# A change to a kernel

A Trainium2 kernel in Tile for eight cores. Each change is traced through the code before it is run; then its result is given, and at the end why.

## The inputs

From the reference program:

~~~python
kernel_name = 'mk_xattn_ffn_d1_seqx_r4_b8bc81'
~~~

The reference program's inputs, by name, type and shape, before any split over the cores:

~~~text
x: bfloat16 [8, 112, 1024]
ctx_4096: bfloat16 [8, 375, 1024]
L0_xattn_Wq: bfloat16 [1024, 4096]
L0_xattn_Wk: bfloat16 [1024, 512]
L0_xattn_Wv: bfloat16 [1024, 512]
L0_xattn_Wo: bfloat16 [4096, 1024]
L0_ffn_gate_w: bfloat16 [1024, 8]
L0_ffn_up_w: bfloat16 [1024, 2048]
L0_ffn_down_w: bfloat16 [2048, 1024]
L0_ffn_fc1_w: bfloat16 [1024, 512]
L0_ffn_fc2_w: bfloat16 [512, 1024]
L0_ffn_expert_w: bfloat16 [512, 512]
L0_ffn_ln_gamma: bfloat16 [1024]
L0_ffn_ln_beta: bfloat16 [1024]
~~~

## The kernel

This version passes the check below.

~~~python
import contextlib
import ml_dtypes
import numpy as np
import concourse.bass as bass
import concourse.tile as tile
from concourse import mybir
from concourse.libnrt import (
    PhysicalAddress,
    TRN2_NUM_CORES_PER_NODE,
    get_dma_mask_from_physical,
    logical_to_physical_core_id,
)
from concourse.kernels.custom_comms.operand import DstId, remote_transfer
BF = mybir.dt.bfloat16
F32 = mybir.dt.float32
ACTF = mybir.ActivationFunctionType
ALU = mybir.AluOpType
AX = mybir.AxisListType
D = 1024
NT = 112
NC_ = 375
KV = NT + NC_
KVP = 512
H2 = NT // 2
EPS = 1e-5
XPAD = 384
LAP = XPAD - NC_
CN = ((128, 128, 128, KV - XPAD), (128, 128, NC_ - 256, NT))
CS = ((0, 128, 256, XPAD), (0, 128, 256, NC_))
def input_shard_spec():
    pair = ("core_a", "core_b")
    return {
        "x": (pair, None, None),
        "ctx_4096": (pair, None, None),
        "L0_xattn_Wq": (None, "hbm"),
        "L0_xattn_Wk": (None, "hbm"),
        "L0_xattn_Wv": (None, "hbm"),
        "L0_xattn_Wo": ("hbm", None),
    }
def _arm_info(arm):
    rank = arm.logical % 8
    first = arm.logical - rank
    phys = [
        logical_to_physical_core_id(
            (first + r) % TRN2_NUM_CORES_PER_NODE, arm.node_id_4, trn_type="TRN2"
        )
        for r in range(8)
    ]
    return rank, phys
def _engines(ps, pd, n=16):
    mask = get_dma_mask_from_physical(ps, pd)
    mine = [e for e in range(16) if mask >> e & 1][:n]
    return sum(1 << e for e in mine), len(mine)
def kernel(tc, ins, outs):
    nc = tc.nc
    x_in, ctx_in = ins["x"], ins["ctx_4096"]
    wq_in, wk_in, wv_in, wo_in = (ins["L0_xattn_" + n] for n in ("Wq", "Wk", "Wv", "Wo"))
    f = {n: ins["L0_ffn_" + n] for n in ("gate_w", "up_w", "down_w", "fc1_w", "fc2_w", "expert_w", "ln_gamma", "ln_beta")}
    out = outs[0]
    ET = mybir.EngineType
    ident_d = nc.inline_tensor(np.eye(128).astype(ml_dtypes.bfloat16), name="ident_table")
    nc.scalar.preload_act_table_set("natural_log_exp_and_others")
    with (
        tc.sbuf_pool(name="w", bufs=1) as wp,
        tc.sbuf_pool(name="work", bufs=2) as sp,
        tc.psum_pool(name="psc", bufs=2) as p_sc,
        tc.psum_pool(name="ppt", bufs=2) as p_pt,
        tc.psum_pool(name="pav", bufs=1) as p_av,
        tc.psum_pool(name="pmm", bufs=3) as p_mm,
        tc.tile_pool(name="dram", bufs=1, space=bass.MemoryType.DRAM) as dp,
    ):
        def pers(name, shape, dt=BF, tag=None):
            return wp.tile(shape, dt, name=name, tag=tag or name)
        ident = pers("ident", [128, 128])
        ones = pers("ones", [128, 128])
        onesm = pers("onesm", [128, 128])
        xin = pers("xin", [NT, 2, D])
        wkv = pers("wkv", [128, 2, 8, 256], tag="WKV")
        wk, wv = wkv[:, 0], wkv[:, 1]
        wq = [pers("wq0", [128, 8, 1024], tag="W1"), pers("wq1", [128, 8, 1024], tag="W2")]
        wo = [pers("wo0", [128, 16, 512]), pers("wo1", [128, 16, 512])]
        up = [pers("up0", [128, 8, 1024]), pers("up1", [128, 8, 1024])]
        hTb = [pers("hT0", [128, 8, XPAD], tag="HT0"), pers("hT1", [128, 8, XPAD])]
        ctxs = [(0, 128), (128, 128), (256, NC_ - 256)]
        hT = [[h[:, :, o + a:o + a + n] for a, n in ctxs] for h, o in zip(hTb, (0, LAP))]
        xT = pers("xT", [128, 8, 2, NT])
        q0 = pers("q0", [128, 2, 8, NT])
        q1 = pers("q1", [128, 2, 2, 8, H2])
        kT = [pers("kT_0", [128, 2, KV]), pers("kT_1", [128, 2, KV])]
        v = [pers("v_0", [128, 4, 256]), pers("v_1", [128, 4, 256])]
        a0 = pers("a0", [128, 16, NT])
        a1 = pers("a1", [128, 2, 2, 8, H2])
        part = [pers(f"part{t}", [128, 8, H2]) for t in range(2)]
        recv = [pers(f"recv{t}", [128, 8, H2]) for t in range(2)]
        own0 = pers("own0", [128, 8, H2], F32)
        probs = [pers(f"probs{i}", [128, KVP]) for i in range(6)]
        gamma = pers("gamma", [H2, D])
        beta = pers("beta", [H2, D])
        epst = pers("epst", [128, 1], F32)
        gate = pers("gate", [128, 8, 8])
        exw = pers("exw", [128, 4, 512])
        HALVES, WHOLE = [slice(0, 512), slice(512, D)], [slice(0, D)]
        groups = [(0, 0, H2, WHOLE), (1, 0, H2, HALVES)]
        gath = [[dp.tile([8, g[2], p.stop - p.start], BF, name=f"gath{i}{j}") for j, p in enumerate(g[3])]
                for i, g in enumerate(groups)]
        dma = nc.sync.dma_start
        wkr = wk_in.rearrange("(k p) n -> p k n", p=128)
        adma = nc.scalar.dma_start
        rows = ctx_in.rearrange("b s d -> (b s) d")
        def ctx_load(c):
            nc.sync.dma_start_transpose(out=hTb[0][:, :, c * 128:(c + 1) * 128], in_=rows[c * 128:(c + 1) * 128, :])
        ctx_load(0)
        adma(out=wk, in_=wkr)
        pid = nc.sync.partition_id()
        own = (pid & 1) * H2
        oth = H2 - own
        dma(out=xin[0:H2], in_=x_in[:, bass.ds(oth, H2), :].rearrange("b s d -> s b d"))
        dma(out=xin[H2:NT], in_=x_in[:, bass.ds(own, H2), :].rearrange("b s d -> s b d"))
        ctx_load(1)
        ctx_load(2)
        dma(out=ident[:], in_=ident_d[:])
        dma(out=wv, in_=wv_in.rearrange("(k p) n -> p k n", p=128))
        pid_a = nc.scalar.partition_id()
        wqv = wq_in.rearrange("(k p) n -> p k n", p=128)
        for i in range(4):
            dma(out=wq[0][:, :, i * 256:(i + 1) * 256], in_=wqv[:, :, i * 256:(i + 1) * 256])
        nc.sync.dma_start_transpose(out=hTb[1][:], in_=rows[2 * NC_ - XPAD:2 * NC_, :])
        nc.vector.memset(probs[0][:], 0.0)
        nc.gpsimd.memset(epst[:], EPS)
        nc.gpsimd.memset(ones[:], 1.0)
        nc.gpsimd.memset(onesm[:], 1.0 / D)
        for t in probs[1:]:
            nc.gpsimd.memset(t[:, KV:KVP], 0.0)
        mm = nc.tensor.matmul
        def rstd_of(mv, n):
            rstd = sp.tile([n, 1], F32, name="rstd", tag="rstd")
            nc.scalar.activation(rstd[:], mv[:, 1:2], ACTF.Ln, bias=epst[0:n], scale=1.0)
            nc.scalar.activation(rstd[:], rstd[:], ACTF.Exp, scale=-0.5)
            return rstd
        def aggr(st, n):
            mv = sp.tile([n, 2], F32, name="mv", tag="mv")
            nc.vector.bn_aggr(mv[:], st[:].rearrange("p a b -> p (a b)"))
            return mv
        xn, ln1 = [], {}
        def ln1_stats(b):
            st = sp.tile([NT, 2, 6], F32, name="st", tag="bnst")
            for i in range(2):
                nc.vector.bn_stats(st[:, i, :], xin[:, b, i * 512:(i + 1) * 512])
            ln1[b] = aggr(st, NT)
        def ln1_stats_act(b):
            junk = sp.tile([NT, D], BF, name="junk", tag="xn", bufs=3)
            sums = sp.tile([NT, 2], F32, name="sums", tag="sums")
            nc.scalar.activation(junk[:], xin[:, b, :], ACTF.Copy, accum_out=sums[:, 0:1])
            nc.scalar.activation(junk[:], xin[:, b, :], ACTF.Square, accum_out=sums[:, 1:2])
            mv = sp.tile([NT, 2], F32, name="mv", tag="mv")
            sq = sp.tile([NT, 1], F32, name="msq", tag="msq")
            nc.vector.tensor_scalar(mv[:], sums[:], 1.0 / D, None, op0=ALU.mult)
            nc.vector.tensor_tensor(sq[:], mv[:, 0:1], mv[:, 0:1], op=ALU.mult)
            nc.vector.tensor_tensor(mv[:, 1:2], mv[:, 1:2], sq[:], op=ALU.subtract)
            nc.vector.tensor_scalar(mv[:, 1:2], mv[:, 1:2], 0.0, None, op0=ALU.max)
            ln1[b] = mv
        def ln1_norm(b):
            mv = ln1[b]
            rstd = rstd_of(mv, NT)
            t = sp.tile([NT, D], BF, name=f"xn{b}", tag="xn", bufs=3)
            nc.vector.tensor_scalar(t[:], xin[:, b, :], mv[:, 0:1], rstd[:], op0=ALU.subtract, op1=ALU.mult)
            xn.append(t)
        evac_turn = [0]
        early = [True]
        def evac(dst, src):
            evac_turn[0] ^= 1
            if evac_turn[0] or early[0]:
                nc.scalar.copy(dst, src)
            else:
                nc.vector.tensor_copy(dst, src)
        def x_transpose(b):
            def go():
                ps = p_mm.tile([128, 8, 128], BF, name="tps", tag="mm")
                for k in range(8):
                    nc.tensor.transpose(ps[:, k, 0:NT], xn[b][:, k * 128:(k + 1) * 128], ident[0:NT, 0:NT])
                if b == 0:
                    nc.vector.tensor_copy(xT[:, :, b, :], ps[:, :, 0:NT])
                    nc.vector.tensor_copy(hTb[0][:, :, NC_:XPAD], ps[:, :, 0:LAP])
                else:
                    nc.scalar.copy(xT[:, :, b, :], ps[:, :, 0:NT])
            return go
        def k_ctx(b, c):
            def go():
                ps = p_mm.tile([128, 2, 128], F32, name="kps", tag="mm")
                n = ctxs[c][1]
                for h in range(2):
                    for k in range(8):
                        mm(ps[:, h, 0:n], wk[:, k, h * 128:(h + 1) * 128], hT[b][c][:, k, :], start=(k == 0), stop=(k == 7))
                evac(kT[b][:, :, c * 128:c * 128 + n], ps[:, :, 0:n])
            return go
        def k_x(h):
            def go():
                ps = p_mm.tile([128, 2, NT], F32, name="kxps", tag="mm")
                for k in range(8):
                    mm(ps[:].rearrange("p b n -> p (b n)"), wk[:, k, h * 128:(h + 1) * 128],
                       xT[:, k].rearrange("p b n -> p (b n)"), start=(k == 0), stop=(k == 7))
                nc.vector.tensor_copy(kT[0][:, h, NC_:KV], ps[:, 0, :])
                nc.scalar.copy(kT[1][:, h, NC_:KV], ps[:, 1, :])
            return go
        def v_proj(b, c):
            def go():
                ps = p_mm.tile([128, 512], F32, name="vps", tag="mm")
                n = CN[b][c]
                for k in range(8):
                    if c == 3:
                        lhs = xT[:, k, b, NT - n:NT]
                    elif b == 0:
                        lhs = hTb[0][:, k, c * 128:(c + 1) * 128]
                    else:
                        lhs = hT[b][c][:, k, :]
                    mm(ps[0:n, 0:256], lhs, wv[:, k, :], start=(k == 0), stop=(k == 7))
                evac(v[b][0:n, c, :], ps[0:n, 0:256])
            return go
        SC = float(1.0 / np.sqrt(128.0))
        def q_proj(kv, g):
            def go():
                ps = p_mm.tile([128, 2, 2, NT], F32, name="qps", tag="mm")
                for i in range(2):
                    for k in range(8):
                        mm(ps[:, i].rearrange("p b n -> p (b n)"), wq[kv][:, k, (g + i) * 128:(g + i + 1) * 128],
                           xT[:, k].rearrange("p b n -> p (b n)"), start=(k == 0), stop=(k == 7))
                nc.vector.tensor_scalar(q0[:, kv, g:g + 2, :], ps[:, :, 0, :], SC, None, op0=ALU.mult)
                nc.scalar.mul(
                    q1[:, kv, :, g:g + 2, :].rearrange("p t g n -> p g t n"),
                    ps[:, :, 1, :].rearrange("p g (t n) -> p g t n", t=2), SC)
            return go
        def q_early(g):
            def go():
                ps = p_mm.tile([128, 2, 168], F32, name="qps", tag="mm")
                for i in range(2):
                    for k in range(8):
                        mm(ps[:, i], wq[1][:, k, (g + i) * 128:(g + i + 1) * 128],
                           xT[:, k].rearrange("p b n -> p (b n)")[:, 0:168], start=(k == 0), stop=(k == 7))
                nc.vector.tensor_scalar(q0[:, 1, g:g + 2, :], ps[:, :, 0:NT], SC, None, op0=ALU.mult)
                nc.scalar.mul(q1[:, 1, 0, g:g + 2, :], ps[:, :, NT:168], SC)
            return go
        def q_late(g):
            def go():
                ps = p_mm.tile([128, 4, H2], F32, name="qps", tag="mm")
                for i in range(4):
                    for k in range(8):
                        mm(ps[:, i], wq[1][:, k, (g + i) * 128:(g + i + 1) * 128], xT[:, k, 1, H2:NT],
                           start=(k == 0), stop=(k == 7))
                nc.scalar.mul(q1[:, 1, 1, g:g + 4, :], ps[:], SC)
            return go
        chunks = []
        for kv in range(2):
            qf = q0[:, kv].rearrange("p g n -> p (g n)")
            af = a0[:, kv * 8:(kv + 1) * 8, :].rearrange("p g n -> p (g n)")
            for j in range(7):
                chunks.append((0, kv, 128, qf[:, j * 128:(j + 1) * 128], af[:, j * 128:(j + 1) * 128]))
        for js in (range(4), range(4, 7)):
            for kv in range(2):
                qf = q1[:, kv].rearrange("p t g n -> p (t g n)")
                af = a1[:, kv].rearrange("p t g n -> p (t g n)")
                for j in js:
                    chunks.append((1, kv, 128, qf[:, j * 128:(j + 1) * 128], af[:, j * 128:(j + 1) * 128]))
        NCH = len(chunks)
        state, sums_of = {}, {}
        def stage_s(i):
            b, kv, m, q, _ = chunks[i]
            ps = p_sc.tile([128, 512], F32, name="sps", tag="sc")
            mm(ps[0:m, 0:KV], q, kT[b][:, kv, :], start=True, stop=True)
            nm = sp.tile([128, 1], F32, name="nm", tag="nm", bufs=4)
            nc.vector.tensor_reduce(nm[0:m], ps[0:m, 0:KV], axis=AX.X, op=ALU.max, negate=True)
            pr = probs[i % 6]
            rs = sp.tile([128, 1], F32, name="rs", tag="rs", bufs=4)
            nc.scalar.activation(pr[0:m, 0:KV], ps[0:m, 0:KV], ACTF.Exp, bias=nm[0:m], scale=1.0, accum_out=rs[0:m])
            ri = sp.tile([128, 1], F32, name="ri", tag="ri", bufs=4)
            nc.vector.reciprocal(ri[0:m], rs[0:m])
            sums_of[i] = ri
            if b == 0:
                nc.vector.tensor_scalar(pr[:, 0:KV], pr[:, 0:KV], ri[:], None, op0=ALU.mult)
                pt = sp.tile([128, 4, 128], BF, name="ptd", tag="ptd", bufs=5)
                nc.sync.dma_start_transpose(out=pt[:], in_=pr[:])
                state[i] = pt
                return
            dg = sp.tile([128, 128], BF, name="dg", tag="dg", bufs=4)
            nc.vector.tensor_scalar(dg[0:m, 0:m], ident[0:m, 0:m], ri[0:m], None, op0=ALU.mult)
            state[i] = (pr, dg)
        def stage_t(i):
            b, kv, m, _, _ = chunks[i]
            pr, dg = state.pop(i)
            ps = p_pt.tile([128, 4, 128], F32, name="ptps", tag="pt")
            for c in range(4):
                mm(ps[:, c, 0:m], pr[0:m, CS[b][c]:CS[b][c] + 128], dg[0:m, 0:m], start=True, stop=True)
            pt = sp.tile([128, 4, 128], BF, name="pt", tag="pt", bufs=3)
            nc.scalar.copy(pt[:, :, 0:m], ps[:, :, 0:m])
            state[i] = pt
        def stage_v(i):
            b, kv, m, _, dst = chunks[i]
            pt = state.pop(i)
            pl, tg = (p_pt, "pt") if b == 0 else (p_av, "av")
            ps = pl.tile([128, 128], F32, name="avps", tag=tg)
            for c in range(4):
                n = CN[b][c]
                mm(ps[:, 0:m], v[b][0:n, c, kv * 128:(kv + 1) * 128], pt[0:n, c, 0:m], start=(c == 0), stop=(c == 3))
            if b == 0:
                nc.scalar.copy(dst, ps[:, 0:m])
            else:
                nc.vector.tensor_copy(dst, ps[:, 0:m])
        wo_t = {}
        def wo_both(c):
            def go():
                if c % 4 == 0:
                    wo_t[0] = p_mm.tile([128, 4, NT], F32, name="wops", tag="mm")
                ps = wo_t[0]
                for h in range(16):
                    mm(ps[:, c % 4, :], wo[c // 4][:, h, (c % 4) * 128:(c % 4 + 1) * 128], a0[:, h, :],
                       start=(h == 0), stop=False, skip_group_check=True)
                mm(ps[:, c % 4, H2:NT], xin[:, 0, c * 128:(c + 1) * 128], ident[0:NT, H2:NT],
                   start=False, stop=True, skip_group_check=True)
                if c % 4 == 3:
                    nc.vector.tensor_copy(part[0][:, c - 3:c + 1, :], ps[:, :, 0:H2])
                    nc.scalar.copy(own0[:, c - 3:c + 1, :], ps[:, :, H2:NT])
            return go
        def wo_peer(c):
            def go():
                if c == 0:
                    wo_t[1] = p_mm.tile([128, 8, H2], F32, name="wop", tag="mm")
                ps = wo_t[1]
                for h in range(16):
                    mm(ps[:, c, :], wo[c // 4][:, h, (c % 4) * 128:(c % 4 + 1) * 128], a1[:, h // 8, 0, h % 8, :],
                       start=(h == 0), stop=(h == 15))
                if c == 7:
                    evac(part[1][:], ps[:])
            return go
        ffn = {0: {}, 1: {}}
        ffw = {}
        def wo_own(c):
            def go():
                if c == 0:
                    wo_t[2] = p_mm.tile([128, 8, H2], F32, name="woo", tag="mm")
                ps = wo_t[2]
                for h in range(16):
                    mm(ps[:, c, :], wo[c // 4][:, h, (c % 4) * 128:(c % 4 + 1) * 128], a1[:, h // 8, 1, h % 8, :],
                       start=(h == 0), stop=False)
                mm(ps[:, c, :], xin[:, 1, c * 128:(c + 1) * 128], ident[0:NT, H2:NT], start=False, stop=True)
                if c == 7:
                    S = ffn[1]
                    S["x2"] = sp.tile([128, 8, H2], BF, name="x2", tag="x2")
                    S["sq"] = sp.tile([128, 8, H2], BF, name="sq", tag="sq")
                    nc.vector.tensor_tensor(S["x2"][:], ps[:], recv[1][:], op=ALU.add)
                    nc.vector.tensor_tensor(S["sq"][:], S["x2"][:], S["x2"][:], op=ALU.mult)
            return go
        def x2_first():
            S = ffn[0]
            S["x2"] = sp.tile([128, 8, H2], BF, name="x2", tag="x2")
            S["sq"] = sp.tile([128, 8, H2], BF, name="sq", tag="sq")
            nc.gpsimd.tensor_tensor(S["x2"][:], own0[:], recv[0][:], op=ALU.add)
            nc.vector.tensor_tensor(S["sq"][:], S["x2"][:], S["x2"][:], op=ALU.mult)
        def ln2(t):
            S = ffn[t]
            def go():
                ps = p_mm.tile([128, 2, H2], F32, name="lnps", tag="mm")
                for i, s in enumerate((S["x2"], S["sq"])):
                    for k in range(8):
                        mm(ps[:, i, :], onesm[:], s[:, k, :], start=(k == 0), stop=(k == 7))
                mean = sp.tile([128, H2], F32, name="mean", tag="mean")
                var = sp.tile([128, H2], F32, name="var", tag="var")
                yc = sp.tile([128, 8, H2], F32, name="yc", tag="yc", bufs=1)
                nc.vector.tensor_copy(mean[:], ps[:, 0, :])
                nc.vector.tensor_tensor(var[:], mean[:], mean[:], op=ALU.mult)
                nc.vector.tensor_tensor(var[:], ps[:, 1, :], var[:], op=ALU.subtract)
                nc.vector.tensor_scalar(var[:], var[:], 0.0, None, op0=ALU.max)
                nc.scalar.activation(var[:], var[:], ACTF.Ln, bias=epst[:], scale=1.0)
                nc.scalar.activation(var[:], var[:], ACTF.Exp, scale=-0.5)
                nc.vector.tensor_tensor(yc[:], S["x2"][:], mean[:].unsqueeze(1).to_broadcast([128, 8, H2]), op=ALU.subtract)
                S["yT"] = sp.tile([128, 8, H2], BF, name="yT", tag="yT")
                nc.vector.tensor_tensor(S["yT"][:], yc[:], var[:].unsqueeze(1).to_broadcast([128, 8, H2]), op=ALU.mult)
            return go
        tail = [{} for _ in groups]
        def x2_rows(gi):
            t, lo, n, _ = groups[gi]
            G = tail[gi]
            def unit(i):
                def go():
                    if "xb" not in G:
                        G["xb"] = sp.tile([n, D], BF, name="xb", tag="xn", bufs=3)
                    ps = p_sc.tile([n, 512], F32, name="x2ps", tag="sc")
                    for c in range(4):
                        mm(ps[:, c * 128:(c + 1) * 128], ffn[t]["x2"][:, i * 4 + c, lo:lo + n], ident[:], start=True, stop=True)
                    nc.vector.tensor_tensor(G["xb"][:, HALVES[i]], ps[:], beta[0:n, HALVES[i]], op=ALU.add)
                return go
            return [unit(i) for i in range(2)]
        def ffn_units(t):
            S = ffn[t]
            def gate_u():
                ps = p_mm.tile([H2, 8], F32, name="gps", tag="mm")
                for k in range(8):
                    mm(ps[:], S["yT"][:, k, :], gate[:, k, :], start=(k == 0), stop=(k == 7))
                top = sp.tile([H2, 8], F32, name="top", tag="top")
                nc.vector.max(top[:], ps[:])
                rw = sp.tile([H2, 1], F32, name="rw", tag="rw")
                nc.vector.tensor_tensor(rw[:], top[:, 0:1], top[:, 1:2], op=ALU.add)
                dg = sp.tile([H2, H2], BF, name="rwd", tag="rwd")
                nc.vector.tensor_scalar(dg[:], ident[0:H2, 0:H2], rw[:], None, op0=ALU.mult)
                S["dg"] = dg
            def fc1_u():
                ps = p_mm.tile([128, 4, H2], F32, name="f1ps", tag="mm")
                for m in range(4):
                    for k in range(8):
                        mm(ps[:, m, :], ffw["fc1"][:, k, m * 128:(m + 1) * 128], S["yT"][:, k, :], start=(k == 0), stop=(k == 7))
                z = sp.tile([128, 4, H2], BF, name="z", tag="z")
                nc.scalar.copy(z[:], ps[:])
                S["z"] = z
            hid = S["hid"] = sp.tile([128, 16, H2], BF, name="hid", tag="hid")
            def up_u(j):
                def go():
                    ps = p_mm.tile([128, 4, H2], F32, name="ups", tag="mm")
                    for m in range(4):
                        for k in range(8):
                            lo = (j % 2) * 512 + m * 128
                            mm(ps[:, m, :], up[j // 2][:, k, lo:lo + 128], S["yT"][:, k, :],
                               start=(k == 0), stop=(k == 7))
                    r = sp.tile([128, 4, H2], BF, name="relu", tag="relu")
                    nc.scalar.activation(r[:], ps[:], ACTF.Relu)
                    nc.vector.tensor_tensor(hid[:, j * 4:(j + 1) * 4, :], r[:], r[:], op=ALU.mult)
                return go
            def bc_u():
                ps = p_mm.tile([128, H2], F32, name="bcps", tag="mm")
                mm(ps[:], ones[0:H2, :], S["dg"][:], start=True, stop=True)
                bc = sp.tile([128, H2], F32, name="bc", tag="bc")
                nc.vector.tensor_copy(bc[:], ps[:])
                S["bc"] = bc
            def ex_u():
                ps = p_mm.tile([128, 4, H2], F32, name="exps", tag="mm")
                for m in range(4):
                    for k in range(4):
                        mm(ps[:, m, :], exw[:, k, m * 128:(m + 1) * 128], S["z"][:, k, :], start=(k == 0), stop=(k == 3))
                e = sp.tile([128, 4, H2], BF, name="ex", tag="ex")
                nc.vector.tensor_tensor(e[:], ps[:], S["bc"][:].unsqueeze(1).to_broadcast([128, 4, H2]), op=ALU.mult)
                S["ex"] = e
            return dict(gate=gate_u, fc1=fc1_u, up=[up_u(j) for j in range(4)], bc=bc_u, ex=ex_u)
        def tail_units(gi):
            t, lo, n, _ = groups[gi]
            S, G = ffn[t], tail[gi]
            last = gi == len(groups) - 1
            pool, tag = (p_sc, "sc") if gi == 1 else (p_pt, "pt")
            def down_u(c):
                def go():
                    q = c // 2
                    if c % 2 == 0 or last and c == 7:
                        G["dps"] = p_mm.tile([128, 2, n], F32, name="dps", tag="mm")
                    ps = G["dps"]
                    for i in range(16):
                        mm(ps[:, c % 2, :], ffw[f"down{c // 4}"][:, i, (c % 4) * 128:(c % 4 + 1) * 128], S["hid"][:, i, lo:lo + n],
                           start=(i == 0), stop=False)
                    for i in range(4):
                        mm(ps[:, c % 2, :], ffw["fc2"][:, i, c * 128:(c + 1) * 128], S["ex"][:, i, lo:lo + n], start=False, stop=(i == 3))
                    if last and c >= 6:
                        if c == 6:
                            G["sT", q] = sp.tile([128, 2, n], BF, name="sT", tag="sT", bufs=4)
                            nc.scalar.copy(G["sT", q][:, 0, :], ps[:, 0, :])
                        else:
                            nc.vector.tensor_copy(G["sT", q][:, 1, :], ps[:, 1, :])
                    elif c % 2:
                        sT = sp.tile([128, 2, n], BF, name="sT", tag="sT", bufs=4)
                        nc.scalar.copy(sT[:], ps[:])
                        G["sT", q] = sT
                return go
            if last:
                where = [(0, 512), (512, 384), (896, 128)]
            else:
                where = [(0, 512), (512, 512)]
            def back_u(j):
                c0, w = where[j]
                def go():
                    if j == 0:
                        G["st"] = sp.tile([n, len(where), 6], F32, name="fst", tag=f"fst{gi}")
                    pl, tg = (p_av, "av") if last and j == 2 else (pool, tag)
                    ps = G["fin", j] = pl.tile([n, 512], F32, name="finps", tag=tg)
                    for c in range(c0 // 128, (c0 + w) // 128):
                        mm(ps[:, c * 128 - c0:(c + 1) * 128 - c0], G["sT", c // 2][:, c % 2, :], ident[:], start=True, stop=True)
                    nc.vector.bn_stats(G["st"][:, j, :], ps[:, 0:w])
                return go
            def fin_u():
                mv = aggr(G["st"], n)
                rstd = rstd_of(mv, n)
                nmr = sp.tile([n, 1], F32, name="nmr", tag="nmr")
                u = sp.tile([n, D], BF, name="u", tag="nrm")
                r = G["res"] = sp.tile([n, D], BF, name="res", tag="res")
                if last:
                    lo, hi = HALVES
                    ngm = sp.tile([n, 1], F32, name="ngm", tag="ngm")
                    nc.vector.tensor_scalar(ngm[:], mv[:, 0:1], -1.0, None, op0=ALU.mult)
                    nc.vector.scalar_tensor_tensor(u[:, lo], G["fin", 0][:], mv[:, 0:1], gamma[0:n, lo], op0=ALU.subtract, op1=ALU.mult)
                    nc.scalar.activation(nmr[:], ngm[:], ACTF.Identity, scale=rstd[:])
                    for j in (1, 2):
                        c0, w = where[j]
                        nc.scalar.activation(u[:, c0:c0 + w], G["fin", j][:, 0:w], ACTF.Identity, bias=nmr[:], scale=rstd[:])
                    nc.vector.tensor_scalar(u[:, lo], u[:, lo], rstd[:], None, op0=ALU.mult)
                    nc.vector.tensor_tensor(r[:, lo], u[:, lo], G["xb"][:, lo], op=ALU.add)
                    nc.vector.tensor_tensor(u[:, hi], u[:, hi], gamma[0:n, hi], op=ALU.mult)
                    nc.vector.tensor_tensor(r[:, hi], u[:, hi], G["xb"][:, hi], op=ALU.add)
                else:
                    nc.vector.scalar_tensor_tensor(nmr[:], mv[:, 0:1], -1.0, rstd[:], op0=ALU.mult, op1=ALU.mult)
                    for i, h in enumerate(HALVES):
                        nc.scalar.activation(u[:, h], G["fin", i][:], ACTF.Identity, bias=nmr[:], scale=rstd[:])
                    for i, h in enumerate(HALVES):
                        e = nc.vector if i else nc.gpsimd
                        e.tensor_tensor(u[:, h], u[:, h], gamma[0:n, h], op=ALU.mult)
                        e.tensor_tensor(r[:, h], u[:, h], G["xb"][:, h], op=ALU.add)
            return [down_u(c) for c in range(8)], [back_u(j) for j in range(len(where))], fin_u
        GROUPS = [list(range(8))]
        POOL = [mybir.EngineType.Pool]
        NARMS = 4 * TRN2_NUM_CORES_PER_NODE
        coll = contextlib.ExitStack()
        cc = []
        def open_collective():
            cc.append(coll.enter_context(tc.collective(
                replica_groups=GROUPS, shared_outs=[r[:] for r in recv] + [g[:] for gt in gath for g in gt], sems=6)))
        def send_peer(t):
            tcc = cc[0]
            for arm in tc.SwitchCoreId(POOL, n=NARMS):
                rank, phys = _arm_info(arm)
                pd = phys[rank ^ 1]
                mask, n = _engines(phys[rank], pd)
                pa = PhysicalAddress.from_phys(pd)
                tcc.remote_dma_fused([remote_transfer(
                    dst_ids=[DstId(rid=arm.pa.rid, pnc=pa.pnc)], dma_engine_mask=mask,
                    remote_sem=tcc.sems[t].sem, src=part[t][:].rearrange("p a b -> p (a b)"),
                    dst=recv[t][:].rearrange("p a b -> p (a b)"))])
                tcc.wait_inc(tcc.sems[t], n, acquire=[recv[t][:]])
        def send_out(gi):
            tcc = cc[0]
            t, lo, n, pieces = groups[gi]
            res = tail[gi]["res"]
            for arm in tc.SwitchCoreId(POOL, n=NARMS):
                rank, phys = _arm_info(arm)
                for i, p in enumerate(pieces):
                    sem = tcc.sems[2 + gi + i]
                    if rank == 0:
                        total = sum(_engines(phys[r], phys[0])[1] for r in range(1, 8))
                        tcc.wait_inc(sem, total, acquire=[gath[gi][i][:]])
                    else:
                        mask, ne = _engines(phys[rank], phys[0])
                        pa = PhysicalAddress.from_phys(phys[0])
                        tcc.remote_dma_fused([remote_transfer(
                            dst_ids=[DstId(rid=arm.pa.rid, pnc=pa.pnc)], dma_engine_mask=mask,
                            remote_sem=sem.sem, src=res[:, p], dst=gath[gi][i][rank, :, :])])
            nc.sync.dma_start(out=out[t, lo:lo + n, :], in_=res[:])
            ov = out[:].rearrange("(k b) s d -> b k s d", b=2)
            for i, p in enumerate(pieces):
                gv = gath[gi][i][:].rearrange("(k h) s d -> h k s d", h=2)
                nc.sync.dma_start(out=ov[t, :, H2 + lo:H2 + lo + n, p], in_=gv[1], cond=(pid == 0))
                if gi == 0:
                    nc.sync.dma_start(out=ov[t, 1:4, lo:lo + n, p], in_=gv[0, 1:4], cond=(pid == 0))
                else:
                    nc.scalar.dma_start(out=ov[t, 1:4, lo:lo + n, p], in_=gv[0, 1:4], cond=(pid_a == 0))
        with tc.manual_schedule(engines={ET.PE, ET.Activation, ET.DVE, ET.SP}):
            wps = p_mm.tile([128, 512], F32, name="wps", tag="mm")
            def warm(n):
                for _ in range(n):
                    mm(wps[:], probs[0][:, 0:128], probs[0][:], start=True, stop=True)
            warm(10)
            ln1_stats(0)
            k_ctx(0, 0)()
            ln1_stats_act(1)
            ln1_norm(0)
            ln1_norm(1)
            warm(3)
            k_ctx(0, 1)()
            k_ctx(0, 2)()
            v_proj(0, 0)()
            x_transpose(0)()
            x_transpose(1)()
            v_proj(0, 1)()
            pieces = []
            def later(tile_, rows_, cols, src):
                def go(after=None):
                    t, view = tile_(), src()
                    dst = t[:, rows_, cols]
                    if after is not None:
                        nc.vector.tensor_copy(dst[0:1, 0, 0:1], after)
                    dma(out=dst, in_=view)
                pieces.append(go)
            def made(name, shape, tag):
                if name not in ffw:
                    ffw[name] = pers(name, shape, tag=tag)
                return ffw[name]
            def weight(tile_, src, nk, step, col0, ncol):
                for k in range(0, nk, step):
                    later(tile_, slice(k, k + step), slice(0, ncol),
                          lambda k=k: src.rearrange("(k p) n -> p k n", p=128)[:, k:k + step, col0:col0 + ncol])
            for i in range(4):
                later(lambda: wq[1], slice(0, 8), slice(i * 256, (i + 1) * 256),
                      lambda i=i: wqv[:, :, 1024 + i * 256:1024 + (i + 1) * 256])
            for i in range(2):
                weight(lambda i=i: wo[i], wo_in, 16, 2, i * 512, 512)
            weight(lambda: made("fc1", [128, 8, 512], "HT0"), f["fc1_w"], 8, 4, 0, 512)
            weight(lambda: gate, f["gate_w"], 8, 8, 0, 8)
            for i in range(2):
                weight(lambda i=i: up[i], f["up_w"], 8, 2, i * 1024, 1024)
            weight(lambda: exw, f["expert_w"], 4, 4, 0, 512)
            weight(lambda: made("down0", [128, 16, 512], "W1"), f["down_w"], 16, 4, 0, 512)
            weight(lambda: made("fc2", [128, 4, 1024], "WKV"), f["fc2_w"], 4, 2, 0, 1024)
            for i in range(2):
                later(lambda: made("down1", [128, 16, 512], "W2"), slice(0, 16), slice(i * 256, (i + 1) * 256),
                      lambda i=i: f["down_w"].rearrange("(k p) n -> p k n", p=128)[:, :, 512 + i * 256:768 + i * 256])
            for p in pieces[:4]:
                p()
            del pieces[:4]
            early[0] = False
            for h in range(2):
                k_x(h)()
            v_proj(0, 2)()
            v_proj(0, 3)()
            for g in range(0, 4, 2):
                q_proj(0, g)()
        with tc.manual_schedule(engines={ET.PE, ET.SP}):
            B0 = 14
            fills = {i: [] for i in range(NCH + 3)}
            def spread(units, lo, hi):
                n = hi - lo
                for j, u in enumerate(units):
                    fills[lo + j * n // len(units)].append(u)
            f0 = ffn_units(0)
            f1 = ffn_units(1)
            spread([q_proj(0, 4), q_proj(0, 6), q_early(0), k_ctx(1, 0), q_early(2), k_ctx(1, 1), q_early(4), k_ctx(1, 2),
                    q_early(6)] + [v_proj(1, c) for c in range(4)], 0, 18)
            spread([wo_both(c) for c in range(8)], 19, 23)
            fills[18] += [q_late(0)]
            fills[23] += [q_late(4)]
            spread([wo_peer(c) for c in range(8)], 25, 29)
            fills[27] += [ln2(0)]
            fills[29] += [f0["fc1"], f0["gate"]]
            fills[30] += [f0["up"][0], f0["up"][1], f0["bc"]]
            for s in range(NCH + 3):
                if s < NCH:
                    stage_s(s)
                fl = fills[s]
                for u in fl[:len(fl) // 2]:
                    u()
                if B0 <= s - 2 < NCH:
                    stage_t(s - 2)
                for u in fl[len(fl) // 2:]:
                    u()
                if 0 <= s - 5 < B0:
                    stage_v(s - 5)
                if B0 <= s - 3 < NCH:
                    stage_v(s - 3)
                if s < B0:
                    pieces.pop(0)()
                elif s < NCH:
                    for _ in range(2 if s % 4 == 2 else 1):
                        pieces.pop(0)(sums_of[s][0:1])
                elif s == NCH:
                    for p in pieces:
                        p()
                if s == 24:
                    dma(out=gamma[:], in_=f["ln_gamma"][:].unsqueeze(0).to_broadcast([H2, D]))
                    dma(out=beta[:], in_=f["ln_beta"][:].unsqueeze(0).to_broadcast([H2, D]))
                if s == 18:
                    settled = sp.tile([128, 1], BF, name="settled", tag="settled", bufs=1)
                    nc.gpsimd.tensor_copy(settled[:], a0[:, 15, NT - 1:NT])
                    open_collective()
                if s == 22:
                    send_peer(0)
                    x2_first()
                if s == 28:
                    send_peer(1)
            for u in (f0["ex"], f0["up"][2], f0["up"][3]):
                u()
            for c in range(4):
                wo_own(c)()
        with tc.manual_schedule(engines={ET.PE}):
            for c in range(4, 8):
                wo_own(c)()
            dn, bk, fin = tail_units(0)
            dn[0]()
            dn[1]()
            ln2(1)()
            for c in range(2, 6):
                dn[c]()
            bk[0]()
            for u in x2_rows(0):
                u()
            f1["gate"]()
            f1["fc1"]()
            f1["up"][0]()
            dn[6]()
            dn[7]()
            f1["bc"]()
            f1["ex"]()
            bk[1]()
            f1["up"][1]()
            f1["up"][2]()
            f1["up"][3]()
            for u in x2_rows(1):
                u()
            dn, bk, fin1 = tail_units(1)
            dn[0]()
            fin()
            send_out(0)
            for c in range(1, 5):
                dn[c]()
            bk[0]()
            dn[5]()
            dn[6]()
            dn[7]()
            bk[1]()
            bk[2]()
            fin1()
            send_out(1)
            coll.close()
~~~

## The check

Each version is built for the chip and then run in the instruction-level simulator with its race detector on. The run must end, and the outputs must be finite and agree with the reference within bounds. A version can fail by a data race, a semaphore race, a deadlock, NaN or inf, wrong values, a read of memory that it has not written, or a refusal by the build. The simulator fills memory that was never written with NaN and refuses most reads of bytes that still belong to an earlier tile. Tile gives a tile its slot at its first write; tiles of one tag take their slots in the order in which the code first writes them, while other ready work may be reordered; a deadlock over slots is found when the kernel is built.

## Change 1, to the kernel above

~~~diff
--- before.py
+++ after.py
@@ -25,8 +25,8 @@
 EPS = 1e-5
 XPAD = 384
 LAP = XPAD - NC_
-CN = ((128, 128, 128, KV - XPAD), (128, 128, NC_ - 256, NT))
-CS = ((0, 128, 256, XPAD), (0, 128, 256, NC_))
+CN = (128, 128, 128, KV - XPAD)
+NDT = 22
 def input_shard_spec():
     pair = ("core_a", "core_b")
     return {
@@ -80,7 +80,7 @@
         wq = [pers("wq0", [128, 8, 1024], tag="W1"), pers("wq1", [128, 8, 1024], tag="W2")]
         wo = [pers("wo0", [128, 16, 512]), pers("wo1", [128, 16, 512])]
         up = [pers("up0", [128, 8, 1024]), pers("up1", [128, 8, 1024])]
-        hTb = [pers("hT0", [128, 8, XPAD], tag="HT0"), pers("hT1", [128, 8, XPAD])]
+        hTb = [pers("hT0", [128, 8, XPAD], tag="HT0"), pers("hT1", [128, 8, XPAD + 16])]
         ctxs = [(0, 128), (128, 128), (256, NC_ - 256)]
         hT = [[h[:, :, o + a:o + a + n] for a, n in ctxs] for h, o in zip(hTb, (0, LAP))]
         xT = pers("xT", [128, 8, 2, NT])
@@ -124,7 +124,7 @@
         wqv = wq_in.rearrange("(k p) n -> p k n", p=128)
         for i in range(4):
             dma(out=wq[0][:, :, i * 256:(i + 1) * 256], in_=wqv[:, :, i * 256:(i + 1) * 256])
-        nc.sync.dma_start_transpose(out=hTb[1][:], in_=rows[2 * NC_ - XPAD:2 * NC_, :])
+        nc.sync.dma_start_transpose(out=hTb[1][:, :, 0:XPAD], in_=rows[2 * NC_ - XPAD:2 * NC_, :])
         nc.vector.memset(probs[0][:], 0.0)
         nc.gpsimd.memset(epst[:], EPS)
         nc.gpsimd.memset(ones[:], 1.0)
@@ -183,6 +183,7 @@
                     nc.vector.tensor_copy(hTb[0][:, :, NC_:XPAD], ps[:, :, 0:LAP])
                 else:
                     nc.scalar.copy(xT[:, :, b, :], ps[:, :, 0:NT])
+                    nc.scalar.copy(hTb[1][:, :, XPAD:XPAD + LAP], ps[:, :, 0:LAP])
             return go
         def k_ctx(b, c):
             def go():
@@ -205,14 +206,12 @@
         def v_proj(b, c):
             def go():
                 ps = p_mm.tile([128, 512], F32, name="vps", tag="mm")
-                n = CN[b][c]
+                n = CN[c]
                 for k in range(8):
                     if c == 3:
                         lhs = xT[:, k, b, NT - n:NT]
-                    elif b == 0:
-                        lhs = hTb[0][:, k, c * 128:(c + 1) * 128]
                     else:
-                        lhs = hT[b][c][:, k, :]
+                        lhs = hTb[b][:, k, b * LAP + c * 128:b * LAP + (c + 1) * 128]
                     mm(ps[0:n, 0:256], lhs, wv[:, k, :], start=(k == 0), stop=(k == 7))
                 evac(v[b][0:n, c, :], ps[0:n, 0:256])
             return go
@@ -274,7 +273,7 @@
             ri = sp.tile([128, 1], F32, name="ri", tag="ri", bufs=4)
             nc.vector.reciprocal(ri[0:m], rs[0:m])
             sums_of[i] = ri
-            if b == 0:
+            if i < NDT:
                 nc.vector.tensor_scalar(pr[:, 0:KV], pr[:, 0:KV], ri[:], None, op0=ALU.mult)
                 pt = sp.tile([128, 4, 128], BF, name="ptd", tag="ptd", bufs=5)
                 nc.sync.dma_start_transpose(out=pt[:], in_=pr[:])
@@ -288,19 +287,19 @@
             pr, dg = state.pop(i)
             ps = p_pt.tile([128, 4, 128], F32, name="ptps", tag="pt")
             for c in range(4):
-                mm(ps[:, c, 0:m], pr[0:m, CS[b][c]:CS[b][c] + 128], dg[0:m, 0:m], start=True, stop=True)
+                mm(ps[:, c, 0:m], pr[0:m, c * 128:(c + 1) * 128], dg[0:m, 0:m], start=True, stop=True)
             pt = sp.tile([128, 4, 128], BF, name="pt", tag="pt", bufs=3)
             nc.scalar.copy(pt[:, :, 0:m], ps[:, :, 0:m])
             state[i] = pt
         def stage_v(i):
             b, kv, m, _, dst = chunks[i]
             pt = state.pop(i)
-            pl, tg = (p_pt, "pt") if b == 0 else (p_av, "av")
+            pl, tg = (p_pt, "pt") if i < NDT - 2 else (p_av, "av")
             ps = pl.tile([128, 128], F32, name="avps", tag=tg)
             for c in range(4):
-                n = CN[b][c]
+                n = CN[c]
                 mm(ps[:, 0:m], v[b][0:n, c, kv * 128:(kv + 1) * 128], pt[0:n, c, 0:m], start=(c == 0), stop=(c == 3))
-            if b == 0:
+            if i < NDT:
                 nc.scalar.copy(dst, ps[:, 0:m])
             else:
                 nc.vector.tensor_copy(dst, ps[:, 0:m])
@@ -624,74 +623,72 @@
             f1 = ffn_units(1)
             spread([q_proj(0, 4), q_proj(0, 6), q_early(0), k_ctx(1, 0), q_early(2), k_ctx(1, 1), q_early(4), k_ctx(1, 2),
                     q_early(6)] + [v_proj(1, c) for c in range(4)], 0, 18)
-            spread([wo_both(c) for c in range(8)], 19, 23)
             fills[18] += [q_late(0)]
-            fills[23] += [q_late(4)]
-            spread([wo_peer(c) for c in range(8)], 25, 29)
-            fills[27] += [ln2(0)]
-            fills[29] += [f0["fc1"], f0["gate"]]
-            fills[30] += [f0["up"][0], f0["up"][1], f0["bc"]]
+            spread([wo_both(c) for c in range(5)] + [q_late(4)] + [wo_both(c) for c in range(5, 8)], 19, 26)
+            spread([wo_peer(c) for c in range(8)], 27, 31)
             for s in range(NCH + 3):
                 if s < NCH:
                     stage_s(s)
                 fl = fills[s]
                 for u in fl[:len(fl) // 2]:
                     u()
-                if B0 <= s - 2 < NCH:
+                if NDT <= s - 2 < NCH:
                     stage_t(s - 2)
                 for u in fl[len(fl) // 2:]:
                     u()
-                if 0 <= s - 5 < B0:
+                if 0 <= s - 5 < NDT:
                     stage_v(s - 5)
-                if B0 <= s - 3 < NCH:
+                if NDT <= s - 3 < NCH:
                     stage_v(s - 3)
                 if s < B0:
                     pieces.pop(0)()
+                elif s < NDT:
+                    if s % 3:
+                        pieces.pop(0)(sums_of[s][0:1])
                 elif s < NCH:
-                    for _ in range(2 if s % 4 == 2 else 1):
-                        pieces.pop(0)(sums_of[s][0:1])
-                elif s == NCH:
-                    for p in pieces:
-                        p()
+                    pieces.pop(0)(sums_of[s][0:1])
                 if s == 24:
                     dma(out=gamma[:], in_=f["ln_gamma"][:].unsqueeze(0).to_broadcast([H2, D]))
                     dma(out=beta[:], in_=f["ln_beta"][:].unsqueeze(0).to_broadcast([H2, D]))
-                if s == 18:
+                if s == NDT + 4:
                     settled = sp.tile([128, 1], BF, name="settled", tag="settled", bufs=1)
-                    nc.gpsimd.tensor_copy(settled[:], a0[:, 15, NT - 1:NT])
+                    nc.gpsimd.tensor_copy(settled[:], a1[:, 1, 1, 1, 7:8])
                     open_collective()
-                if s == 22:
                     send_peer(0)
                     x2_first()
-                if s == 28:
-                    send_peer(1)
-            for u in (f0["ex"], f0["up"][2], f0["up"][3]):
+            send_peer(1)
+        with tc.manual_schedule(engines={ET.PE}):
+            for c in range(8):
+                wo_own(c)()
+            ln2(0)()
+            for p in pieces:
+                p(ffn[1]["x2"][0:1, 0, 0:1])
+            f0["fc1"]()
+            f0["gate"]()
+            f0["up"][0]()
+            f0["up"][1]()
+            ln2(1)()
+            for u in (f0["bc"], f0["ex"], f0["up"][2], f0["up"][3]):
                 u()
-            for c in range(4):
-                wo_own(c)()
-        with tc.manual_schedule(engines={ET.PE}):
-            for c in range(4, 8):
-                wo_own(c)()
             dn, bk, fin = tail_units(0)
             dn[0]()
             dn[1]()
-            ln2(1)()
-            for c in range(2, 6):
-                dn[c]()
-            bk[0]()
-            for u in x2_rows(0):
-                u()
             f1["gate"]()
             f1["fc1"]()
             f1["up"][0]()
-            dn[6]()
-            dn[7]()
+            dn[2]()
+            dn[3]()
             f1["bc"]()
             f1["ex"]()
-            bk[1]()
             f1["up"][1]()
+            bk[0]()
             f1["up"][2]()
             f1["up"][3]()
+            for u in x2_rows(0):
+                u()
+            for c in range(4, 8):
+                dn[c]()
+            bk[1]()
             for u in x2_rows(1):
                 u()
             dn, bk, fin1 = tail_units(1)
~~~

### Trace

1. The hunks in order.
- Constants: `CN` becomes one tuple (128, 128, 128, 103), `CS` goes, and `NDT = 22` is new.
- `hT1` grows from 384 to 400 columns, and its load transpose writes `0:XPAD`.
- `x_transpose(1)` gains a ScalarE copy into `hTb[1][:, :, 384:393]`.
- `v_proj` takes one formula for both batches.
- `stage_s` and `stage_v` branch on `NDT` and `stage_t` slices `c * 128`, touching tags `ptd`, `pt`, `av` and buffers `a0`, `a1`.
- The loop moves the fills, pieces, `settled`, collective and sends.
- The PE-only block is reordered, and the leftover pieces wait on `ffn[1]["x2"]`.

2. Key order of batch 1. The load takes rows 366..749, so context row 0 sits at column LAP = 9 and row 374 at 383. The new copy puts x tokens 0..8 at 384..392. `v_proj(1, c)` reads 9..136, 137..264 and 265..392; c = 3 reads `xT[..., 9:112]`, 103 rows. Keys 0..383 and 384..486 result, matching `kT[1]`, where `k_x` writes from column 375. Columns 393..399 are never written, but the last slice ends at 393, so nothing reads them.

3. Does anyone else use the old layout? `stage_t` now slices `c * 128`; c = 3 reads 384:512, whose last 25 columns are the zeros from `nc.gpsimd.memset(t[:, KV:KVP], 0.0)` and the full memset of `probs[0]`. `stage_v` uses `n = CN[c]` on both operands. `v[1]` chunk 2 now has 128 written rows, chunk 3 has 103. Both sides agree.

4. Is the strided transpose destination legal? The Trainium skill, DMA Bandwidth & Descriptors, asks for 2-byte data, a partition dim that is a multiple of 16, and 32-byte SBUF alignment. The row step is 400 * 2 = 800 = 25 * 32 bytes. `ctx_load` also writes a stepped destination. The ScalarE copy reads bf16 PSUM and writes SBUF, a legal pair, on columns disjoint from the DMA's. `ps` is released after both copies. Nothing here refuses.

5. Space in bytes per partition, rounding each tile to 32. Persistent: ident/ones/onesm 768, xin 4096, WKV 8192, W1 and W2 32768, wo 32768, up 32768, HT0 8192 (fc1 is larger), hT1 6400, xT/q0/q1 10752, kT 3904, v 4096, a0/a1 7168, part/recv/own0 5376, probs 6144, gamma/beta 4096, epst and gate 160, exw 4096: 171744. Work: xn 6144, ptd 5120, dg 1024, pt 3072, x2/sq 3584, mean/var 896, yc 1792, z 896, hid 3584, relu/bc/ex 2240, sT 896, nrm/res 8192, small tags about 1632: about 39072. The total is about 210816 against about 208 KiB. The growth of 256 fits.

6. Loop by hand. Chunks 0..13 are batch 0; 14..17 and 18..21 are batch 1 with j = 0..3 for kv 0 and 1; 22..27 are j = 4..6. `stage_v(s - 5)` runs for s = 5..26. `stage_t` runs at s = 24..29 and `stage_v(s - 3)` at s = 25..30. At s = 25 come V(20) and V(22), at 26 V(21) and V(23), at 30 V(27). Each `state` entry is popped in the right form: chunks below 22 hold a tile, later ones `(pr, dg)` until `stage_t`.

7. Can the five `ptd` slots lock? The transpose of chunk 19 needs slot 4, freed by V(14), which PE issues at s = 19 after `stage_s(19)`. V(14) needs transpose 14 and `v[1]`, whose last projection is unit 12 of 13 at 12 * 18 // 13 = 16. SP's earlier pieces at s = 14, 16, 17 and 19 need old chunks' `ri` and, for fc1, the release of hT0, last read in the opening block. `probs[i % 6]` is rewritten six chunks later, behind the tracked DMA read. No ring of waits closes.

8. PSUM. V(18) and V(19) share `pt` with T(22) and T(23), two slots; V(20) onward use `av`, one slot. Each tile is emptied by ScalarE or VectorE without needing a later PE instruction. Pools total 2 + 2 + 1 + 3 = 8 banks. `wo_both` keeps one `mm` tile over s = 19..21 and another over 22..25; `q_late(4)` at 22 finds another of the three.

9. Producers of Q. Chunk 21 (kv 1, j = 3, columns 384..511) crosses into t = 1, g = 0..1, which `q_late(0)` writes at s = 18. Chunk 25 needs g = 1..3; chunk 26 (640..767) needs g = 3..5, with 4 and 5 from `q_late(4)` at s = 22. All precede their readers.

10. Output projections. `wo_both(0)` at 19 follows V(13) at 18. `wo[1]`'s last piece is the sixteenth: fourteen before s = 14, then s = 14 and 16; `wo_both(4)` is at 22. `wo_peer` at 27..30 reads t = 0, finished by V(21) at 26. `wo_own` follows V(27).

11. Remote traffic against transposes. The removed anchor was `a0[:, 15, NT - 1:NT]`, chunk 13's last column. The new one is `a1[:, 1, 1, 1, 7:8]`: 448 + 56 + 7 = 511, chunk 21's last column, and chunk 21 is the last transposed. V(21) is emitted in the same iteration before the copy. PE matmuls complete in program order per the Trainium skill's TensorE page, so V(21) landing implies every transpose was consumed. How the collective's entry orders peers is not printed; the call and its position after the anchor keep their form.

12. Sends. `part[0]` is complete at `wo_both(7)`, s = 25, before `send_peer(0)` at 26; `own0` likewise before `x2_first`. `part[1]` comes from `wo_peer(7)` at 30, before `send_peer(1)`. Does a core wait on its peer before sending? Recv 1 is acquired after its own send, and `x2` of t = 1 reads it afterward; within each exchange every core's send stands before its wait for that exchange's data. Semaphore indices and counts are unchanged.

13. Pieces: 36 remain after the first four. 14 + 5 + 6 = 25 are issued in the loop: wo, fc1, gate, `up0` and half of `up1`. Eleven remain: two of `up1`, exw, four down0, two fc2, two down1. They are emitted after `wo_own(7)` sets `ffn[1]["x2"]`, and before `f0["ex"]`, `f0["up"][2]` and `dn[0]`. `fc1`, `gate`, `up[0]` readers precede them but use loop-loaded pieces. The gate copy is [1, 1] to [1, 1]. Tags W1, W2 and WKV have had their last old reads by s = 22.

14. Tail order. `bk[0]` needs sT 0 and 1, made by `dn[1]` and `dn[3]`; `bk[1]` follows `dn[7]`. Group 0 holds both `pt` slots until `fin()`; `x2_rows` uses `sc`, freed at each add, before group 1 takes `sc`. Four sT slots are released by `bk[1]` before group 1. `gate` precedes `bc`, and `bc` and `fc1` precede `ex`, in both groups. `yc` with one slot is freed by ln2(0)'s own multiply.

15. Weighing: no fault is left. The riskiest new access is `v_proj(1, 2)` reading columns 384..392, closed by `nc.scalar.copy(hTb[1][:, :, XPAD:XPAD + LAP], ps[:, :, 0:LAP])`. The next is the remote send after 22 transposes, with the moved `settled` read emitted before it. The forecast is that the version passes.

Verdict before the run: it passes the check (chance of passing: 86 in 100).

### Result

The version passed the check.

## Why change 1 passed

A near version read memory that it had not written, or went out of bounds:

~~~text
concourse.bass_interp.WorkerFailure: Worker process crashed during simulation: 1 (exit code 1), 2 (exit code 1), 3 (exit code 1), 4 (exit code 1), 5 (exit code 1), 6 (exit code 1), 7 (exit code 1), 8 (exit code 1)
Worker 1 raised RuntimeError: Attempt to read data for sbuf tensor a1_136 (id: 27) accessed memory that's uninitialized
(The other workers' errors are in this exception's `raised`, and on stderr.)
~~~

From that version to this one:

~~~diff
--- before.py
+++ after.py
@@ -653,5 +653,5 @@
                 if s == NDT + 4:
                     settled = sp.tile([128, 1], BF, name="settled", tag="settled", bufs=1)
-                    nc.gpsimd.tensor_copy(settled[:], a1[:, 1, 1, 1, 15:16])
+                    nc.gpsimd.tensor_copy(settled[:], a1[:, 1, 1, 1, 7:8])
                     open_collective()
                     send_peer(0)
~~~

The likeliest break was the read that is meant to delay the collective until the last `dma_start_transpose` has been consumed. In `a1[:, 1, 1, 1, 7:8]` the flat column of head half 1 is 448 + 56 + 7 = 511, the last column of chunk 21. `stage_v(s - 5)` emits V(21) at s = 26, and `if s == NDT + 4` issues the copy later in that same iteration. The writer therefore stands in the code before the reader, and Tile can order the two.

The near version differs in one index: `15:16` gives 448 + 56 + 15 = 519. That column lies in 512..639, which is chunk 25, and its `stage_v(s - 3)` runs only at s = 28. At s = 26 no instruction has written it. Tile finds no earlier writer and adds no wait, so the copy reads bytes that nothing has filled. The message says so: `a1_136` "accessed memory that's uninitialized", with all eight workers crashing. It names the tensor only; that the Pool copy is the reader follows from the one changed line.

The deciding rule comes from the code and the message: a dependency reaches back only to a write already emitted. The rest of the hand-over holds too: batch 1's keys run straight through the nine copied x columns.

The trace in hindsight. The forecast was right. Step 11 decided it: it recomputed 448 + 56 + 7 = 511, placed it in chunk 21 and put V(21) before the copy in the same iteration. Step 15 ranked the `v_proj(1, 2)` columns above it, while the near version failed at the anchor. Three details are false, and none changes the forecast. Step 5 leaves out the tag `yT`, two slots of 896 bytes: the work tiles come to about 40864 and the total to about 212608, which still fits in about 212,800 with about 200 bytes to spare. Step 13 says that the readers of `fc1`, `gate` and `up[0]` precede the leftover pieces, but `for p in pieces:` stands before `f0["fc1"]()`; those readers follow the pieces and use weights loaded in the loop. In step 7 the piece at s = 19 is not an earlier one: it is emitted after the transpose of chunk 19.

The pass settles the conclusions of steps 5, 7 and 8 for the build, and step 2's key order for the values. Step 11 left the collective's entry to lines not printed. Whether remote writes stay apart from a peer's transposes on a chip is therefore not run.

To carry over. When a read of one element serves as an anchor for ordering, and is moved to another buffer or loop trip, turn its index into a flat column, find the chunk that writes it, and check that this write is emitted earlier in the code than the read.
